# Pool program of the second layer's attention phase: pacing of the expert-output gathers and slicing of the output-bias add

A Trainium2 kernel in raw Bass, reviewed for correctness before it was run.

## The reference

~~~python
import numpy as np
import jax
import jax.numpy as jnp
def _softmax(x, axis=-1):
    return jax.nn.softmax(x, axis=axis)
def _gelu(x):
    return jax.nn.gelu(x, approximate=True)
def _silu(x):
    return jax.nn.silu(x)
def _sigmoid(x):
    return jax.nn.sigmoid(x)
def _layernorm(x, axis=-1, eps=1e-05):
    m = jnp.mean(x, axis=axis, keepdims=True)
    v = jnp.var(x, axis=axis, keepdims=True)
    return (x - m) / jnp.sqrt(v + eps)
def _scatter_add(tgt, idx, src, axis=0):
    return tgt.at[idx].add(src)
def _segment_sum(src, seg, n):
    return jax.ops.segment_sum(src, seg, n)
kernel_name = 'mk_early_fusion_d2_tok_img1024_r4_8a9f63'
def setup_inputs(seed: int=0):
    np.random.seed(seed)
    _w = jnp.asarray
    def _rec_inputs():
        import jax
        import jax.numpy as jnp
        _rk = jax.random.key(seed)
        x = -0.00016672 + 0.999947 * jax.random.normal(jax.random.fold_in(_rk, 1), (32, 3, 96, 96), jnp.float32)
        txt = -0.000196989 + 0.577976 * jax.random.normal(jax.random.fold_in(_rk, 2), (32, 32, 256), jnp.float32)
        return (x, txt)
    x, txt = _rec_inputs()
    def _L0_tok_setup():
        import jax, jax.numpy as jnp
        import numpy as np
        PATCH = 16
        D_MODEL = 256
        def patchify(imgs, p):
            n, c, H, W = imgs.shape
            h, w = (H // p, W // p)
            x = imgs.reshape(n, c, h, p, w, p)
            x = jnp.einsum('nchpwq->nhwpqc', x)
            return x.reshape(n, h * w, p * p * c)
        key = jax.random.key(seed)
        k1, k2, k3 = jax.random.split(key, 3)
        val = jax.random.normal(k1, (64, 3, 96, 96), dtype=jnp.float32)
        in_dim = PATCH * PATCH * 3
        bound = 1.0 / np.sqrt(in_dim)
        W = jax.random.uniform(k2, (D_MODEL, in_dim), dtype=jnp.float32, minval=-bound, maxval=bound)
        b = jax.random.uniform(k3, (D_MODEL,), dtype=jnp.float32, minval=-bound, maxval=bound)
        return {'val': val, 'W': W, 'b': b}
    _L0_tok_all = _L0_tok_setup()
    _L0_tok_in = {k: v for k, v in _L0_tok_all.items() if k in ('W', 'b')}
    del _L0_tok_all
    def _L0_attn_setup():
        import jax, jax.numpy as jnp
        import numpy as np
        D_MODEL = 256
        N_HEADS = 16
        WINDOW = 64
        SEQ = 1024
        BATCH = 1
        NEG_INF = -1e+30
        key = jax.random.key(seed)
        ks = jax.random.split(key, 5)
        scale = 0.02
        inp = {'x': jax.random.normal(ks[0], (BATCH, SEQ, D_MODEL), jnp.float32)}
        for i, name in enumerate(['Wq', 'Wk', 'Wv', 'Wo']):
            inp[name] = jax.random.normal(ks[1 + i], (D_MODEL, D_MODEL), jnp.float32) * scale
        for name in ['bq', 'bk', 'bv', 'bo']:
            inp[name] = jnp.zeros((D_MODEL,), jnp.float32)
        return inp
    _L0_attn_all = _L0_attn_setup()
    _L0_attn_in = {k: v for k, v in _L0_attn_all.items() if k in ('Wq', 'bq', 'Wk', 'bk', 'Wv', 'bv', 'Wo', 'bo')}
    del _L0_attn_all
    def _L0_ffn_setup():
        import jax, jax.numpy as jnp
        import numpy as np
        H = 256
        I = 128
        E = 64
        G = 8
        TOPK_GROUP = 4
        K = 8
        I_SH = 256
        SCALE = 2.5
        def _route(x, router_w, e_bias):
            T = x.shape[0]
            scores = jax.nn.sigmoid(x.astype(jnp.float32) @ router_w.T.astype(jnp.float32))
            sfc = jax.lax.stop_gradient(scores) + e_bias[None, :]
            group_scores = jax.lax.top_k(sfc.reshape(T, G, E // G), 2)[0].sum(-1)
            _, gidx = jax.lax.top_k(group_scores, TOPK_GROUP)
            gmask = jax.nn.one_hot(gidx, G, dtype=sfc.dtype).sum(1)
            smask = jnp.repeat(gmask, E // G, axis=1)
            masked = jnp.where(smask > 0, sfc, 0.0)
            _, topk_idx = jax.lax.top_k(masked, K)
            w = jnp.take_along_axis(scores, topk_idx, axis=1)
            w = w / (w.sum(-1, keepdims=True) + 1e-20)
            return (topk_idx, w * SCALE)
        key = jax.random.key(seed)
        ks = jax.random.split(key, 9)
        s = 0.02
        return {'hidden_states': jax.random.normal(ks[0], (2, 256, H), jnp.float32), 'router_w': jax.random.normal(ks[1], (E, H), jnp.float32) * s, 'e_bias': jnp.zeros((E,), jnp.float32), 'Wg': jax.random.normal(ks[2], (E, H, I), jnp.float32) * s, 'Wu': jax.random.normal(ks[3], (E, H, I), jnp.float32) * s, 'Wd': jax.random.normal(ks[4], (E, I, H), jnp.float32) * s, 'SWg': jax.random.normal(ks[5], (H, I_SH), jnp.float32) * s, 'SWu': jax.random.normal(ks[6], (H, I_SH), jnp.float32) * s, 'SWd': jax.random.normal(ks[7], (I_SH, H), jnp.float32) * s}
    _L0_ffn_all = _L0_ffn_setup()
    _L0_ffn_in = {k: v for k, v in _L0_ffn_all.items() if k in ('router_w', 'e_bias', 'Wg', 'Wu', 'Wd', 'SWg', 'SWu', 'SWd')}
    del _L0_ffn_all
    def _L1_attn_setup():
        import jax, jax.numpy as jnp
        import numpy as np
        EMBED_DIM = 256
        NUM_HEADS = 16
        HEAD_DIM = EMBED_DIM // NUM_HEADS
        SCALING = HEAD_DIM ** (-0.5)
        key = jax.random.key(seed)
        k1, k2, k3, k4, k5 = jax.random.split(key, 5)
        B, S, E, H = (2, 512, EMBED_DIM, NUM_HEADS)
        x = jax.random.normal(k1, (B, S, E), dtype=jnp.float32)
        W_A = jax.random.normal(k2, (H, E), dtype=jnp.float32) * E ** (-0.5)
        W_V = jax.random.normal(k3, (E, E), dtype=jnp.float32) * E ** (-0.5)
        W_O = jax.random.normal(k4, (E, E), dtype=jnp.float32) * E ** (-0.5)
        b_O = jax.random.normal(k5, (E,), dtype=jnp.float32) * 0.01
        return {'x': x, 'W_A': W_A, 'W_V': W_V, 'W_O': W_O, 'b_O': b_O}
    _L1_attn_all = _L1_attn_setup()
    _L1_attn_in = {k: v for k, v in _L1_attn_all.items() if k in ('W_A', 'W_V', 'W_O', 'b_O')}
    del _L1_attn_all
    def _L1_ffn_setup():
        import jax, jax.numpy as jnp
        import numpy as np
        B, S, D, F, E = (4, 512, 256, 1024, 8)
        key = jax.random.key(seed)
        ks = jax.random.split(key, 7)
        s1 = 1.0 / np.sqrt(D)
        s2 = 1.0 / np.sqrt(F)
        x = jax.random.normal(ks[0], (B, S, D), dtype=jnp.float32)
        W1 = jax.random.uniform(ks[1], (E, D, F), jnp.float32, -s1, s1)
        b1 = jax.random.uniform(ks[2], (E, F), jnp.float32, -s1, s1)
        W2 = jax.random.uniform(ks[3], (E, F, D), jnp.float32, -s2, s2)
        b2 = jax.random.uniform(ks[4], (E, D), jnp.float32, -s2, s2)
        Wr = jax.random.uniform(ks[5], (D, E), jnp.float32, -s1, s1)
        br = jax.random.uniform(ks[6], (E,), jnp.float32, -s1, s1)
        return {'x': x, 'W1': W1, 'b1': b1, 'W2': W2, 'b2': b2, 'Wr': Wr, 'br': br}
    _L1_ffn_all = _L1_ffn_setup()
    _L1_ffn_in = {k: v for k, v in _L1_ffn_all.items() if k in ('W1', 'b1', 'W2', 'b2', 'Wr', 'br')}
    del _L1_ffn_all
    return {'x': x, 'txt': txt, 'L0_tok_W': _L0_tok_in['W'], 'L0_tok_b': _L0_tok_in['b'], 'L0_attn_Wq': _L0_attn_in['Wq'], 'L0_attn_bq': _L0_attn_in['bq'], 'L0_attn_Wk': _L0_attn_in['Wk'], 'L0_attn_bk': _L0_attn_in['bk'], 'L0_attn_Wv': _L0_attn_in['Wv'], 'L0_attn_bv': _L0_attn_in['bv'], 'L0_attn_Wo': _L0_attn_in['Wo'], 'L0_attn_bo': _L0_attn_in['bo'], 'L0_ffn_router_w': _L0_ffn_in['router_w'], 'L0_ffn_e_bias': _L0_ffn_in['e_bias'], 'L0_ffn_Wg': _L0_ffn_in['Wg'], 'L0_ffn_Wu': _L0_ffn_in['Wu'], 'L0_ffn_Wd': _L0_ffn_in['Wd'], 'L0_ffn_SWg': _L0_ffn_in['SWg'], 'L0_ffn_SWu': _L0_ffn_in['SWu'], 'L0_ffn_SWd': _L0_ffn_in['SWd'], 'L1_attn_W_A': _L1_attn_in['W_A'], 'L1_attn_W_V': _L1_attn_in['W_V'], 'L1_attn_W_O': _L1_attn_in['W_O'], 'L1_attn_b_O': _L1_attn_in['b_O'], 'L1_ffn_W1': _L1_ffn_in['W1'], 'L1_ffn_b1': _L1_ffn_in['b1'], 'L1_ffn_W2': _L1_ffn_in['W2'], 'L1_ffn_b2': _L1_ffn_in['b2'], 'L1_ffn_Wr': _L1_ffn_in['Wr'], 'L1_ffn_br': _L1_ffn_in['br']}
def reference(x, txt, L0_tok_W, L0_tok_b, L0_attn_Wq, L0_attn_bq, L0_attn_Wk, L0_attn_bk, L0_attn_Wv, L0_attn_bv, L0_attn_Wo, L0_attn_bo, L0_ffn_router_w, L0_ffn_e_bias, L0_ffn_Wg, L0_ffn_Wu, L0_ffn_Wd, L0_ffn_SWg, L0_ffn_SWu, L0_ffn_SWd, L1_attn_W_A, L1_attn_W_V, L1_attn_W_O, L1_attn_b_O, L1_ffn_W1, L1_ffn_b1, L1_ffn_W2, L1_ffn_b2, L1_ffn_Wr, L1_ffn_br):
    import jax
    import jax.numpy as jnp
    def _L0_tok_ref(val, W, b):
        import jax, jax.numpy as jnp
        import numpy as np
        PATCH = 16
        D_MODEL = 256
        def patchify(imgs, p):
            n, c, H, W = imgs.shape
            h, w = (H // p, W // p)
            x = imgs.reshape(n, c, h, p, w, p)
            x = jnp.einsum('nchpwq->nhwpqc', x)
            return x.reshape(n, h * w, p * p * c)
        patches = patchify(val, PATCH)
        return jnp.einsum('nld,md->nlm', patches, W) + b
    def _L0_attn_ref(x, Wq, bq, Wk, bk, Wv, bv, Wo, bo):
        import jax, jax.numpy as jnp
        import numpy as np
        D_MODEL = 256
        N_HEADS = 16
        WINDOW = 64
        SEQ = 1024
        BATCH = 1
        NEG_INF = -1e+30
        B, S, D = x.shape
        H = N_HEADS
        hd = D // H
        q = (x @ Wq + bq).reshape(B, S, H, hd).transpose(0, 2, 1, 3)
        k = (x @ Wk + bk).reshape(B, S, H, hd).transpose(0, 2, 1, 3)
        v = (x @ Wv + bv).reshape(B, S, H, hd).transpose(0, 2, 1, 3)
        scale = 1.0 / jnp.sqrt(jnp.asarray(hd, x.dtype))
        scores = jnp.einsum('bhqd,bhkd->bhqk', q, k) * scale
        i = jnp.arange(S)[:, None]
        j = jnp.arange(S)[None, :]
        allowed = (j <= i) & (i - j < WINDOW)
        scores = jnp.where(allowed, scores, NEG_INF)
        attn = jax.nn.softmax(scores, axis=-1)
        out = jnp.einsum('bhqk,bhkd->bhqd', attn, v)
        out = out.transpose(0, 2, 1, 3).reshape(B, S, D)
        return out @ Wo + bo
    def _L0_ffn_ref(hidden_states, router_w, e_bias, Wg, Wu, Wd, SWg, SWu, SWd):
        import jax, jax.numpy as jnp
        import numpy as np
        H = 256
        I = 128
        E = 64
        G = 8
        TOPK_GROUP = 4
        K = 8
        I_SH = 256
        SCALE = 2.5
        def _route(x, router_w, e_bias):
            T = x.shape[0]
            scores = jax.nn.sigmoid(x.astype(jnp.float32) @ router_w.T.astype(jnp.float32))
            sfc = jax.lax.stop_gradient(scores) + e_bias[None, :]
            group_scores = jax.lax.top_k(sfc.reshape(T, G, E // G), 2)[0].sum(-1)
            _, gidx = jax.lax.top_k(group_scores, TOPK_GROUP)
            gmask = jax.nn.one_hot(gidx, G, dtype=sfc.dtype).sum(1)
            smask = jnp.repeat(gmask, E // G, axis=1)
            masked = jnp.where(smask > 0, sfc, 0.0)
            _, topk_idx = jax.lax.top_k(masked, K)
            w = jnp.take_along_axis(scores, topk_idx, axis=1)
            w = w / (w.sum(-1, keepdims=True) + 1e-20)
            return (topk_idx, w * SCALE)
        orig_shape = hidden_states.shape
        x = hidden_states.reshape(-1, orig_shape[-1])
        T = x.shape[0]
        topk_idx, topk_w = _route(x, router_w, e_bias)
        coef = jnp.zeros((T, E), topk_w.dtype).at[jnp.arange(T)[:, None], topk_idx].add(topk_w)
        g = jnp.einsum('th,ehi->tei', x, Wg)
        u = jnp.einsum('th,ehi->tei', x, Wu)
        h = jax.nn.silu(g) * u * coef[:, :, None]
        moe_out = jnp.einsum('tei,eih->th', h, Wd)
        shared = jax.nn.silu(x @ SWg) * (x @ SWu) @ SWd
        return (moe_out + shared).reshape(orig_shape)
    def _L1_attn_ref(x, W_A, W_V, W_O, b_O):
        import jax, jax.numpy as jnp
        import numpy as np
        EMBED_DIM = 256
        NUM_HEADS = 16
        HEAD_DIM = EMBED_DIM // NUM_HEADS
        SCALING = HEAD_DIM ** (-0.5)
        B, S, E = x.shape
        H, D = (NUM_HEADS, HEAD_DIM)
        z = jnp.einsum('bse,he->bsh', x, W_A) * SCALING
        z = jax.nn.softmax(z, axis=1)
        zp = jnp.transpose(z, (0, 2, 1))
        i = jnp.arange(S)[:, None]
        j = jnp.arange(S)[None, :]
        idx = (i - j) % S
        tril = (j <= i).astype(x.dtype)
        roll = zp[:, :, idx] * tril
        v = jnp.einsum('bse,fe->bsf', x, W_V).reshape(B, S, H, D)
        out = jnp.einsum('bhij,bjhd->bihd', roll, v).reshape(B, S, E)
        return jnp.einsum('bse,fe->bsf', out, W_O) + b_O
    def _L1_ffn_ref(x, W1, b1, W2, b2, Wr, br):
        import jax, jax.numpy as jnp
        import numpy as np
        B, S, D, F, E = (4, 512, 256, 1024, 8)
        b, s, d = x.shape
        e = Wr.shape[1]
        logits = x @ Wr + br
        idx = jnp.argmax(logits, axis=-1)
        probs = jax.nn.softmax(logits, axis=-1)
        gates = jnp.take_along_axis(probs, idx[..., None], axis=-1)[..., 0]
        xf = x.reshape(-1, d)
        idxf = idx.reshape(-1)
        gf = gates.reshape(-1)
        out = jnp.zeros_like(xf)
        for ei in range(e):
            h = jax.nn.gelu(xf @ W1[ei] + b1[ei], approximate=False)
            y = h @ W2[ei] + b2[ei]
            mask = (idxf == ei).astype(xf.dtype)
            out = out + y * (gf * mask)[:, None]
        return out.reshape(b, s, d)
    h = _L0_tok_ref(x, L0_tok_W, L0_tok_b)
    h = jnp.concatenate([h, txt], axis=1)
    h = h + _L0_attn_ref(_layernorm(h, axis=-1), L0_attn_Wq, L0_attn_bq, L0_attn_Wk, L0_attn_bk, L0_attn_Wv, L0_attn_bv, L0_attn_Wo, L0_attn_bo)
    h = h + _L0_ffn_ref(_layernorm(h, axis=-1), L0_ffn_router_w, L0_ffn_e_bias, L0_ffn_Wg, L0_ffn_Wu, L0_ffn_Wd, L0_ffn_SWg, L0_ffn_SWu, L0_ffn_SWd)
    h = h + _L1_attn_ref(_layernorm(h, axis=-1), L1_attn_W_A, L1_attn_W_V, L1_attn_W_O, L1_attn_b_O)
    h = h + _L1_ffn_ref(_layernorm(h, axis=-1), L1_ffn_W1, L1_ffn_b1, L1_ffn_W2, L1_ffn_b2, L1_ffn_Wr, L1_ffn_br)
    return h
_drawn_inputs = setup_inputs
def setup_inputs(seed=0):
    import zlib
    import numpy as np
    out = dict(_drawn_inputs(seed))
    spreads = {'L0_attn_bq': (0.0, 0.8),
     'L0_attn_bk': (0.0, 0.8),
     'L0_attn_bv': (0.0, 0.1),
     'L0_attn_bo': (0.0, 0.1),
     'L0_ffn_e_bias': (0.0, 0.391)}
    factors = {'L0_attn_Wq': 8.0,
     'L0_attn_Wk': 8.0,
     'L0_ffn_router_w': 3.403,
     'L0_ffn_Wg': 2.839,
     'L0_ffn_Wu': 2.828,
     'L0_ffn_Wd': 2.782,
     'L1_attn_b_O': 3.092,
     'L1_ffn_b1': 8.0,
     'L1_ffn_b2': 7.421,
     'L1_ffn_br': 2.724}
    for name, (base, spread) in spreads.items():
        noise = np.random.default_rng([zlib.crc32(name.encode()), seed]).standard_normal(out[name].shape)
        drawn = base * np.exp(spread * noise) if base else spread * noise
        out[name] = jnp.asarray(drawn.astype(out[name].dtype))
    for name, factor in factors.items():
        out[name] = (out[name] * factor).astype(out[name].dtype)
    return out
~~~

## The kernel before

This version passed the check below.

Parts that the change does not touch are left out, as marked.

~~~python
import concourse.bass as bass
from concourse import mybir
from contextlib import ExitStack
import numpy as np
P = 128
D = 256
DC = D // P
B = 32
NPATCH = 36
NTXT = 32
S = NPATCH + NTXT
T = B * S
NT = T // P
PIN = 768
PC = PIN // P
H = 16
HD = D // H
HC = H // DC
WINDOW = 64
NEG = -1e30
EPS = 1e-5
E0, K0, I0 = 64, 8, 128
G0, KG = 8, 4
SCALE0 = 2.5
REPLACED = -3e38
# ... lines 26 to 29 left out
NDFT = 2 * S - 1
NF = S
TOK0 = T // 2
EBLK = 8
ABLK = 4
UNITS = ABLK * DC
HOT_BUFS = 3
SHARED_EARLY = 8
HOT_PARTS = [(0, 6), (6, 12), (12, NT)]
GUESSED = (0, E1 // 2)
# ... lines 40 to 44 left out
ALU = mybir.AluOpType
LN_EXP_SET = 6
ACT = mybir.ActivationFunctionType
AX = mybir.AxisListType
def constants():
# ... lines 50 to 57 left out
    parts = {
        "ident": np.eye(P),
        "before": (p < np.arange(P)[None, :]) * 1.0,
        "iota": np.tile(np.arange(SLOTS0)[None, :], (P, 1)),
# ... lines 62 to 65 left out
        "group_before": np.tile((g[None, :] < g[:, None]).reshape(1, -1) * 1.0, (P, 1)),
        "head_of": (p // HD == np.arange(HC)[None, :]) * 1.0,
        "down_from": np.tile(E1 - np.arange(E1)[None, :], (P, 1)),
# ... lines 69 to 83 left out
def early_fusion(nc, a, out, upto=99):
    ctx = ExitStack()
    with ctx:
        k = {}
        def sb(name, shape, dt=fp32, stack=ctx):
            return stack.enter_context(nc.sbuf_tensor(name, shape, dt))
# ... lines 90 to 102 left out
        x_rows_1 = nc.dram_tensor("m1_x_rows", (T, D), fp32).ap()
        h_rows_1 = nc.dram_tensor("m1_h_rows", (T, D + 1), fp32).ap()
# ... lines 105 to 118 left out
def sems(nc, k, prefix, names):
    made = [nc.alloc_semaphore(f"{prefix}_{n}") for n in names.split()]
# ... lines 121 to 128 left out
def embed_and_norm(nc, a, k):
    h, xn, xT, cst = k["h"], k["xn"], k["xT"], k["cst"]
    NB = B // EBLK
    COLS = EBLK * NPATCH
    ENDS = [(i + 1) * EBLK * S // P for i in range(NB)]
    BATCHES = list(zip([0] + ENDS[:-1], ENDS))
    with ExitStack() as st:
# ... lines 136 to 143 left out
        ps = st.enter_context(nc.psum_tensor("emb_ps", [P, 2, 512], fp32))
        pt = st.enter_context(nc.psum_tensor("emb_pt", [P, 3, 512], fp32))
        pn = st.enter_context(nc.psum_tensor("emb_pn", [P, 3, 512], fp32))
# ... lines 147 to 151 left out
        PARTS = 3
        PCS = PC // PARTS
# ... lines 154 to 158 left out
        with nc.Block() as block:
# ... lines 160 to 216 left out
            def _(pe):
# ... lines 218 to 240 left out
                def turn_back(i):
                    for t in range(*BATCHES[i]):
                        pe.wait_ge(normed, t + 1)
                        if t >= 3:
                            pe.wait_ge(turn_moved, t - 2)
# ... lines 246 to 259 left out
            def _(dve):
                for i in range(NB):
# ... lines 262 to 276 left out
                    for t in range(lo, hi):
                        nc.vector.tensor_scalar(xn[:, t, :], h[:, t, :], mv[:, t, 0:1], rstd[:, t:t + 1],
                                                ALU.subtract, ALU.mult).then_inc(normed, 1)
def window_attention(nc, a, k, m, aT, wo):
    h, xT = k["h"], k["xT"]
    ident = k["const"]("ident")
    NBLK = B // ABLK
    CB = ABLK * S
    VW = HD + 1
    with ExitStack() as st:
# ... lines 287 to 300 left out
        pscore = s_attn.enter_context(nc.psum_tensor("wa_scores", [P, 2, 2, 512], fp32))
        pturn = s_attn.enter_context(nc.psum_tensor("wa_turn", [P, 2, 512], fp32))
        pout = s_attn.enter_context(nc.psum_tensor("wa_out", [P, 512], fp32))
        pjob = s_attn.enter_context(nc.psum_tensor("wa_job", [P, 512], fp32))
# ... lines 305 to 308 left out
        def four(ap):
            return ap.rearrange("q (g m) n -> q g m n", g=2)
        def jobs(step, first, last):
            before = ("v", step) if step < ABLK else None
            behind = (("q1", "k1")[step], 1) if step < 2 else (("q0", "k0")[step - 4], 0) if step in (4, 5) and not last else None
            late = None if first and step < 4 else ("out", step)
            return [before, behind, late]
        def numbered(first, last):
            n, table = 0, []
            for step in range(UNITS):
# ... lines 319 to 330 left out
        PRO = 2
# ... lines 332 to 338 left out
        with nc.Block() as block:
# ... lines 340 to 347 left out
            def _(pool):
# ... lines 349 to 351 left out
                pool.wait_ge(w_in, 112)
                def add_bias(t):
                    nc.gpsimd.tensor_tensor(h[:, t, :], h[:, t, :], bo[:, :], ALU.add).then_inc(biased, 1)
                def body(blk, table):
                    for step in range(UNITS):
# ... lines 357 to 558 left out
def places(k, st, name, E, K, n_slots):
    sb = lambda n, s, d=fp32: k["sb"](f"{name}_{n}", s, d, st)
    return dict(
        E=E, K=K, n_slots=n_slots, token="token" if K == K0 else "token_1",
# ... lines 563 to 617 left out
def count_places(nc, dve, link, r, pcount, ptotal, ranks_ready, totals_ready):
    E, K = r["E"], r["K"]
# ... lines 620 to 641 left out
def tile_experts(nc, k, link, r, counted):
    E = r["E"]
# ... lines 644 to 660 left out
def attention_and_mixture_0(nc, a, k):
    with ExitStack() as st:
        sb = lambda n, s, d=fp32: k["sb"](f"m0_{n}", s, d, st)
        x_rows = nc.dram_tensor("m0_x_rows", (T, D), fp32).ap()
        y_rows = nc.dram_tensor("m0_y_rows", (SLOTS0 * P, D), fp32).ap()
# ... lines 666 to 684 left out
def join_and_route(nc, k, m, r, aT, wo):
# ... lines 686 to 690 left out
    BATCHES = [(0, 2), (2, 6), (6, 10), (10, 14), (14, NT)]
    batch_of = {t: n for n, (lo, hi) in enumerate(BATCHES) for t in range(lo, hi)}
    with ExitStack() as rs:
# ... lines 694 to 713 left out
        pup = rs.enter_context(nc.psum_tensor("m0_pup", [P, 2, 512], fp32))
        pdown = rs.enter_context(nc.psum_tensor("m0_pdown", [P, 2, 512], fp32))
        pcount = rs.enter_context(nc.psum_tensor("m0_pcount", [P, 3, 512], fp32))
        ptable = rs.enter_context(nc.psum_tensor("m0_ptable", [P, 512], fp32))
# ... lines 718 to 725 left out
        with nc.Block() as block:
            @block.sync
            def _(sp):
                for t in range(NT):
                    sp.wait_ge(normed, t + 1)
                    sp.dma_start(x_rows[t * P:(t + 1) * P, :], xn[:, t, :]).then_inc(rows_out, 16)
                sp.wait_ge(rows_out, NT * 16)
            @block.gpsimd
            def _(pool):
# ... lines 735 to 739 left out
                nc.gpsimd.memset(r["zeros"][:, :], 0.0).then_inc(set_up, 1)
                pool.wait_ge(normed, NT)
                for t in range(SHARED_EARLY):
                    pool.wait_ge(up_moved, t + 1)
# ... lines 744 to 787 left out
            def _(pe):
# ... lines 789 to 795 left out
                def turn(t):
                    pe.wait_ge(normed, t + 1)
                    if t >= 2:
                        pe.wait_ge(turn_moved, t - 1)
# ... lines 800 to 810 left out
                BEHIND = 4
                for i in range(NT + BEHIND):
                    if i < NT:
                        project(i)
                    for lo, hi in BATCHES:
                        if i == hi - 1 + BEHIND:
                            for t in range(lo, hi):
                                turn(t)
# ... lines 819 to 826 left out
                def counts_of_bank(bank):
                    for u in range(7):
                        t, n = bank * 8 + u, 7 - u
                        last = bank == 0 and u == 6
                        mm = nc.tensor.matmul(pcount[:, bank, (u + 1) * E0:8 * E0], ones_b[:, :],
                                              chosen_b[:, t, :].unsqueeze(1).broadcast_to([P, n, E0]), start=False, stop=last)
                    return mm
                def counts_of_sums():
# ... lines 835 to 872 left out
            def _(dve):
# ... lines 874 to 882 left out
                def normalise(n):
# ... lines 884 to 888 left out
                    for t in range(lo, hi):
                        nc.vector.tensor_scalar(xn[:, t, :], h[:, t, :], mv[:, t, 0:1], rstd[:, t:t + 1],
                                                ALU.subtract, ALU.mult).then_inc(normed, 1)
                for i in range(NT + 3):
                    if i < NT:
# ... lines 894 to 901 left out
                done = [0]
                def link(ins):
                    done[0] += 1
                    ins.then_inc(chain, 1)
                    dve.wait_ge(chain, done[0])
                vt = nc.vector.tensor_tensor
                dve.wait_ge(routing_in, 80)
                dve.wait_ge(scored, 3)
                link(vt(biased[:, :, :], score[:, :, :], e_bias[:, :].unsqueeze(1).broadcast_to([P, NT, E0]), ALU.add))
                b8 = biased[:, :, :].rearrange("p t (g e) -> p (t g) e", g=G0)
                vt(top1[:, :, :], b8[:, :, 0:4], b8[:, :, 4:8], ALU.max)
                link(vt(low1[:, :, :], b8[:, :, 0:4], b8[:, :, 4:8], ALU.min))
# ... lines 914 to 935 left out
                for t in range(NT):
                    last = nc.vector.max(best8[:, t, :], biased[:, t, :])
                link(last)
                for t in range(NT):
                    last = nc.vector.match_replace(r["rank"][:, t, :], best8[:, t, :], biased[:, t, :], REPLACED)
                link(last)
                nc.vector.tensor_scalar(r["chosen_b"][:, :, :], r["rank"][:, :, :], REPLACED, None, ALU.is_equal)\
                    .then_inc(chosen_ready, 1)
# ... lines 944 to 968 left out
def one_hots_0(nc, dve, r, low_found, low_ready, hot, hot_used):
    def hots(out, n, pair):
        by_pair = r["iota_h"][:, 0:n].rearrange("p (n two) -> p n two", two=2)
        return nc.vector.tensor_tensor(out.rearrange("p k (n two) -> p k n two", two=2),
                                       by_pair.unsqueeze(1).broadcast_to([P, K0, n // 2, 2]),
                                       pair.unsqueeze(2).broadcast_to([P, K0, n // 2, 2]), ALU.is_equal)
    for t in range(NT):
        u = t % HOT_BUFS
# ... lines 977 to 982 left out
def gather_table_0(nc, pe, r, ptable, hot, low_ready, hot_used, tabled, tiles=range(NT)):
    for t in tiles:
        u = t % HOT_BUFS
        pe.wait_ge(hot, t + 1)
        pe.wait_ge(low_ready, t + 1)
        for kk in range(K0):
            mm = nc.tensor.matmul(ptable[:, 0:r["n_slots"]], r["lo_hot"][:, u, kk, :], r["hi_hot"][:, u, kk, :],
                                  start=(t == 0 and kk == 0), stop=(t == NT - 1 and kk == K0 - 1))
        mm.then_inc(tabled if t == NT - 1 else hot_used, 1)
def expert_tiles_0(nc, a, k, ids, tile_expert_row, x_rows, y_rows, r, coef, wt):
    ident = k["const"]("ident")
    R = 8
    ROUNDS = SLOTS0 // R
    UNROLL = 4
    assert (ROUNDS - 1) % UNROLL == 0
    UP = DC * 2 * I0
    W = UP + D
    with ExitStack() as es:
# ... lines 1001 to 1007 left out
        y = sb("y", [P, R, D])
        same = sb("same", [P, K0, E0])
        wsum = sb("wsum", [P, NT])
        pturn = es.enter_context(nc.psum_tensor("x0_pturn", [P, 2, 512], fp32))
        pup = es.enter_context(nc.psum_tensor("x0_pup", [P, 2, 512], fp32))
        pdown = es.enter_context(nc.psum_tensor("x0_pdown", [P, 2, 512], fp32))
        (indexed, gathers, turned, turn_moved, up_done, gated, hid_ready, down_done, down_moved, late_in, weighed) = sems(
            nc, k, "x0", "indexed gathers turned turn_moved up_done gated hid_ready down_done down_moved late_in weighed")
        w_in = ring_sems(nc, k, "x0_w_in", R)
        x_in = ring_sems(nc, k, "x0_x_in", R)
        y_out = ring_sems(nc, k, "x0_y_out", R)
        with nc.Block() as block:
# ... lines 1020 to 1025 left out
            def _(sp):
                def expert_of(n, s):
                    return sp.value_load(tile_expert_row[0:1, bass.ds(s * ROUNDS + n, 1)], min_val=0, max_val=E0 - 1)
                def rows_of(e):
                    return a["experts0"][bass.ds(e, 1), :, :].rearrange("o p n -> (o p) n")
                held = [expert_of(0, s) for s in range(R)]
                for s in range(R):
                    sp.dma_start(w[:, s, :], rows_of(held[s])).then_inc(w_in[s], 16)
                late = k["late"]
                for name in ("w_a", "w_v", "w_o", "wr"):
                    sp.dma_start(late[name][:, :, :], a[name]).then_inc(late_in, 16)
                sp.dma_start(late["b_o"][:, :], a["b_o"].broadcast_to([P, D])).then_inc(late_in, 16)
                sp.dma_start(late["br"][:, :], a["br"].broadcast_to([P, E1])).then_inc(late_in, 16)
                for n in range(1, ROUNDS):
                    for s in range(R):
                        e = expert_of(n, s)
                        sp.wait_ge(down_done, (n - 1) * R + s + 1)
                        sp.dma_start(w[:, s, :], rows_of(e), cond=(e != held[s])).then_inc(w_in[s], 16)
                        held[s] = e
                sp.wait_ge(late_in, 96)
            @block.gpsimd
            def _(pool):
                def take_ids(n, s):
                    nc.gpsimd.tensor_copy(idx[:, s:s + 1], ids[:, bass.ds(s * ROUNDS + n, 1)]).then_inc(indexed, 1)
                def body(first, n):
                    for s in range(R):
                        ahead, at = (n, s + 1) if s + 1 < R else (n + 1, 0)
                        if not first or s + 1 == R:
                            pool.wait_ge(x_in[at], ahead * 16)
# ... lines 1055 to 1065 left out
            def _(pe):
# ... lines 1067 to 1090 left out
                def body(first, n):
                    for s in range(R):
                        turn(first, n, s)
                        if not (first and s < 1):
                            up(n * R + s - 1, (s - 1) % R, n if s else n - 1, first and s < 3)
                        if not (first and s < 2):
                            down(n * R + s - 2, (s - 2) % R, first)
# ... lines 1098 to 1102 left out
            def _(act):
# ... lines 1104 to 1116 left out
                def body(first, n, second=False):
                    for s in range(R):
# ... lines 1119 to 1122 left out
                        if not (first and s < 3):
                            store_y(n if s >= 3 else n - 1, (s - 3) % R)
                body(True, 0)
                body(False, 1, True)
# ... lines 1127 to 1137 left out
            def _(dve):
# ... lines 1139 to 1149 left out
                done = [0]
                def link(ins):
                    done[0] += 1
                    ins.then_inc(weighed, 1)
                    dve.wait_ge(weighed, done[0])
                def choice_part(t, part):
# ... lines 1156 to 1158 left out
                    if part == 0:
                        ins = nc.vector.tensor_tensor(same[:, :, :], r["rank"][:, t, :].unsqueeze(1).broadcast_to([P, K0, E0]),
                                                      r["slot8"][:, t, :].unsqueeze(2).broadcast_to([P, K0, E0]),
                                                      ALU.is_equal)
                    elif part == 1:
                        ins = nc.vector.tensor_tensor(same[:, :, :], same[:, :, :],
                                                      coef[:, t, :].unsqueeze(1).broadcast_to([P, K0, E0]), ALU.mult)
                    else:
                        ins = nc.vector.tensor_reduce(wt[:, t, :], same[:, :, :], AX.X, ALU.add)
                    ins.then_inc(weighed, 1)
                    done[0] = n + 1
                AHEAD = 4
                SPREAD = [(t, part) for t in range(AHEAD, NT) for part in range(3)]
# ... lines 1172 to 1180 left out
                def body(first, n, second=False):
                    for s in range(R):
                        if not (first and s < 1):
                            multiply(first or (second and s == 0), n * R + s - 1, (s - 1) % R)
                        if not (first and s < 2):
                            move_down(first or (second and s < 2), n * R + s - 2, (s - 2) % R, n if s >= 2 else n - 1)
                        if isinstance(n, int) and 0 <= n * R + s - 1 < len(SPREAD):
                            choice_part(*SPREAD[n * R + s - 1])
                assert (1 + UNROLL) * R - 1 >= len(SPREAD)
                body(True, 0)
                body(False, 1, True)
                for n in range(2, 1 + UNROLL):
                    body(False, n)
                with dve.Fori(1 + UNROLL, ROUNDS - UNROLL + 1, UNROLL) as n:
                    for u in range(UNROLL):
                        body(False, n + u)
                multiply(False, SLOTS0 - 1, R - 1)
                move_down(False, SLOTS0 - 2, R - 2, ROUNDS - 1)
                move_down(False, SLOTS0 - 1, R - 1, ROUNDS - 1)
def roll_layer(nc, a, k, r, wt, y_rows, shared_up, shared_down):
    h, xn, xT, late, logit1 = k["h"], k["xn"], k["xT"], k["late"], k["logit1"]
    x_rows = k["x_rows_1"]
    ident = k["const"]("ident")
    fwd = [k["const"]("fwd_re"), k["const"]("fwd_im")]
    inv = [k["const"]("inv_re"), k["const"]("inv_im")]
    GI = 4
    NG = B // GI
    GC = GI * S
    CP = 2 * S
    YR = 4
    def tiles_in(g):
        if not 0 <= g < NG:
            return []
        return list(range(0 if g == 0 else 2 * g + 1, 2 * g + 3))
    def tiles_out(g):
        if not 0 <= g < NG:
            return []
        return list(range(2 * g, NT if g == NG - 1 else 2 * g + 2))
    def pairs_out(g):
        ts = tiles_out(g)
        return [(ts[n] // 2, ts[n:n + 2]) for n in range(0, len(ts), 2)]
    STEPS = NG + 3
    turns, batches = [], []
    for i in range(STEPS):
        for kind, ts in (("in", tiles_in(i - 1)), ("out", tiles_out(i - 3))):
            turns += [(kind, t) for t in ts]
            if ts:
                batches.append((kind, ts[0]))
    turn_at = {key: n for n, key in enumerate(turns)}
    batch_at = {key: n for n, key in enumerate(batches)}
    with ExitStack() as st:
        sb = lambda n, s, d=fp32: k["sb"](f"rl_{n}", s, d, st)
        idx = sb("idx", [P, NT * K0], u32)
        y = sb("y", [P, YR, K0, D])
        eps = sb("eps", [P, 1])
        stats, mv = (sb(n, [P, 2, NT, w]) for n, w in (("stats", 6), ("mv", 2)))
        std, rstd, shift = (sb(n, [P, 2, NT]) for n in ("std", "rstd", "shift"))
        z = sb("z", [H, GI, S])
        zpeak, zsum = sb("zpeak", [H, GI]), sb("zsum", [H, GI])
        zt = sb("zt", [S, GI, H])
        zf = sb("zf", [NF, 2, 2, GI, H])
        v = sb("v", [S, 2, GI, D])
        term = sb("term", [NF, 2, 4, 2 * D])
        prod = sb("prod", [NF, 2, 2, 2, D])
        aT = xT
        x4 = sb("x4", [P, 3, D])
        pz = st.enter_context(nc.psum_tensor("rl_pz", [P, 512], fp32))
        po = st.enter_context(nc.psum_tensor("rl_po", [P, 512], fp32))
        pt = st.enter_context(nc.psum_tensor("rl_pt", [P, 512], fp32))
        pr = st.enter_context(nc.psum_tensor("rl_pr", [P, 2, D], fp32))
        pv = st.enter_context(nc.psum_tensor("rl_pv", [P, 2, D], fp32))
        pf = st.enter_context(nc.psum_tensor("rl_pf", [P, 3, 512], fp32))
        plog = po[:, GC:GC + NT * E1]
        (indexed, set_up, added, in_measured, out_measured, logged, rooted, scaled, normed, turned, turn_moved, z_done, z_moved,
         z_shifted, exped, z_normed, z_turned, zt_moved, zf_done, zf_moved, v_done, v_moved, forwarded, terms, multiplied,
         inverted, out_moved, projected, proj_added, logits, rows_out, chain, biased) = sems(
            nc, k, "rl", "indexed set_up added in_measured out_measured logged rooted scaled normed turned turn_moved z_done "
            "z_moved z_shifted exped z_normed z_turned zt_moved zf_done zf_moved v_done v_moved forwarded terms multiplied "
            "inverted out_moved projected proj_added logits rows_out chain biased")
        sh_up, sh_gated, sh_hid, sh_down, sh_added = sems(nc, k, "rl", "sh_up sh_gated sh_hid sh_down sh_added")
        SHARED = list(range(SHARED_EARLY, NT))
        LATE = len(SHARED)
        sh_gate, sh_hidden = x4[:, 0, :], x4[:, 1:3, :]
        sh_pdown = [pr[:, 0, :], pv[:, 0, :]]
        y_in = ring_sems(nc, k, "rl_y_in", YR)
        weights_in, = sems(nc, k, "rl", "weights_in")
        w1, w2, _, _ = k["late_weights"]
        with nc.Block() as block:
            @block.sync
            def _(sp):
                for g in range(NG):
                    if g == NG - 4:
                        for s, e in enumerate(GUESSED):
                            sp.dma_start(w1[:, s, :, :], a["w1"][e]).then_inc(weights_in, 16)
                            sp.dma_start(w2[:, s, :, :], a["w2"][e]).then_inc(weights_in, 16)
                    for t in tiles_out(g):
                        sp.wait_ge(normed, turn_at["out", t] + 1)
                        sp.dma_start(x_rows[t * P:(t + 1) * P, :], xn[:, t, :]).then_inc(rows_out, 16)
                        sp.dma_start(k["h_rows_1"][t * P:(t + 1) * P, 0:D], h[:, t, :]).then_inc(rows_out, 16)
                sp.wait_ge(rows_out, 2 * NT * 16)
                sp.wait_ge(weights_in, 64)
            @block.gpsimd
            def _(pool):
                nc.gpsimd.tensor_copy(idx[:, :], r["slot"][:, :, :].rearrange("p t k -> p (t k)")).then_inc(indexed, 1)
                nc.gpsimd.memset(eps[:, :], EPS).then_inc(set_up, 1)
                pool.wait_ge(indexed, 1)
                def add_bias(t):
                    pool.wait_ge(normed, turn_at["in", t] + 1)
                    nc.gpsimd.tensor_tensor(h[:, t, :], h[:, t, :], late["b_o"][:, :], ALU.add).then_inc(biased, 1)
                BEHIND = 4
                paced = []
                for n in range(LATE + 2):
                    if n < LATE:
                        paced.append((sh_up, n + 1))
                    if n >= 2:
                        paced.append((sh_down, n - 1))
                for t in range(NT):
                    if t >= YR:
                        pool.wait_ge(added, (t - YR + 1) * K0)
                    for kk in range(K0):
                        n = t * K0 + kk
                        if 1 <= n <= len(paced):
                            pool.wait_ge(*paced[n - 1])
                        nc.gpsimd.indirect_dma_start(y[:, t % YR, kk, :], None, y_rows,
                                                     bass.IndirectOffsetOnAxis(ap=idx[:, n:n + 1], axis=0))\
                            .then_inc(y_in[t % YR], 16)
                    if t >= BEHIND:
                        add_bias(t - BEHIND)
                for t in range(NT - BEHIND, NT):
                    add_bias(t)
            @block.tensor
            def _(pe):
                def turn(kind, t):
                    n = turn_at[kind, t]
                    pe.wait_ge(normed, n + 1)
                    if n:
                        pe.wait_ge(turn_moved, n)
                    for c in range(DC):
                        mm = nc.tensor.transpose(pt[:, c * P:(c + 1) * P], xn[:, t, c * P:(c + 1) * P], ident)
                    mm.then_inc(turned, 1)
                def mix_logits(g):
                    pe.wait_ge(turn_moved, turn_at["in", tiles_in(g)[-1]] + 1)
                    if g:
                        pe.wait_ge(zf_moved, g)
                    for c in range(DC):
                        mm = nc.tensor.matmul(pz[0:H, 0:GC], late["w_a"][:, c, :], xT[:, c, g * GC:(g + 1) * GC],
                                              start=(c == 0), stop=(c == DC - 1))
                    mm.then_inc(z_done, 1)
                def values(g, p):
                    j = g * 2 + p
                    if j:
                        pe.wait_ge(v_moved, j)
                    for b in range(2):
                        n = j * 2 + b
                        for c in range(DC):
                            mm = nc.tensor.matmul(pv[0:S, b, :], xT[:, c, n * S:(n + 1) * S], late["w_v"][:, c, :],
                                                  start=(c == 0), stop=(c == DC - 1))
                    mm.then_inc(v_done, 1)
                def forward(g, p, part):
                    n = (g * 2 + p) * 2 + part
                    pe.wait_ge(v_moved, g * 2 + p + 1)
                    if n >= 3:
                        pe.wait_ge(terms, 2 * (n - 2))
                    nc.tensor.matmul(pf[0:NF, n % 3, :], fwd[part], v[:, g % 2, 2 * p:2 * p + 2, :].rearrange("s b n -> s (b n)"),
                                     start=True, stop=True).then_inc(forwarded, 1)
                def turn_mix(g):
                    pe.wait_ge(z_normed, g + 1)
                    for b in range(GI):
                        mm = nc.tensor.transpose(pz[0:S, b * H:(b + 1) * H], z[:, b, :], ident[0:H, 0:H])
                    mm.then_inc(z_turned, 1)
                def forward_mix(g):
                    pe.wait_ge(zt_moved, g + 1)
                    for part in range(2):
                        mm = nc.tensor.matmul(pz[0:NF, (1 + part) * GI * H:(2 + part) * GI * H], fwd[part],
                                              zt[:, :, :].rearrange("s b m -> s (b m)"), start=True, stop=True)
# ... lines 1356 to 1368 left out
                def project(g, m, ts):
# ... lines 1370 to 1372 left out
                    for s, t in enumerate(ts):
                        for c in range(DC):
                            mm = nc.tensor.matmul(pr[:, s, :], aT[:, c, t * P:(t + 1) * P], late["w_o"][:, c, :],
                                                  start=(c == 0), stop=(c == DC - 1))
                    mm.then_inc(projected, 1)
# ... lines 1378 to 1394 left out
                def choose(t):
                    pe.wait_ge(turn_moved, turn_at["out", t] + 1)
                    for c in range(DC):
                        mm = nc.tensor.matmul(plog[:, t * E1:(t + 1) * E1], x4[:, t % 3, c * P:(c + 1) * P],
                                              late["wr"][:, c, :], start=(c == 0), stop=(c == DC - 1))
                    mm.then_inc(logits, 1)
                def shared_first(n):
# ... lines 1402 to 1478 left out
            def _(act):
# ... lines 1480 to 1495 left out
                def root(kind, ts):
                    which, a, z = int(kind == "out"), ts[0], ts[-1] + 1
                    act.wait_ge(out_measured if which else in_measured, z)
                    nc.scalar.activation(std[:, which, a:z], mv[:, which, a:z, 1], ACT.Ln, bias=eps[:, 0:1])\
                        .then_inc(logged, 1)
                    act.wait_ge(logged, batch_at[kind, ts[0]] + 1)
                    nc.scalar.activation(rstd[:, which, a:z], std[:, which, a:z], ACT.Exp, scale=-0.5).then_inc(rooted, 1)
                def normalise(kind, ts):
                    which = int(kind == "out")
                    act.wait_ge(scaled, batch_at[kind, ts[0]] + 1)
                    for t in ts:
                        nc.scalar.activation(xn[:, t, :], h[:, t, :], ACT.Identity, bias=shift[:, which, t:t + 1],
                                             scale=rstd[:, which, t:t + 1]).then_inc(normed, 1)
                def move_turned(kind, t):
                    act.wait_ge(turned, turn_at[kind, t] + 1)
                    if kind == "in":
                        nc.scalar.activation(xT[:, :, t * P:(t + 1) * P], pt[:, 0:D].rearrange("p (c n) -> p c n", c=DC),
                                             ACT.Copy).then_inc(turn_moved, 1)
                    else:
                        if t >= 3:
                            act.wait_ge(logits, t - 2)
# ... lines 1517 to 1536 left out
                tables = mybir.InstLoadActFuncSet(name=nc.get_next_instruction_name(), engine=mybir.EngineType.Activation,
                                                  act_func_set_id=LN_EXP_SET, ins=[], outs=[])
                nc.scalar.add_instruction(tables)
                for i in range(STEPS):
                    g1, g2, g3 = i - 1, i - 2, i - 3
                    has1, has2 = 0 <= g1 < NG, 0 <= g2 < NG
                    ins, outs = tiles_in(g1), tiles_out(g3)
                    if has2 and not has1:
                        move_out(g2, 0)
# ... lines 1546 to 1550 left out
                        continue
                    if ins:
                        root("in", ins)
                        normalise("in", ins)
                    for t in ins:
                        move_turned("in", t)
                    if outs:
# ... lines 1558 to 1575 left out
            def _(dve):
                done = [0]
                def link(ins):
                    done[0] += 1
                    ins.then_inc(chain, 1)
                    dve.wait_ge(chain, done[0])
                def combine(t):
                    dve.wait_ge(y_in[t % YR], (t // YR + 1) * K0 * 16)
                    for kk in range(K0):
                        if kk:
                            dve.wait_ge(added, t * K0 + kk)
                        nc.vector.scalar_tensor_tensor(h[:, t, :], y[:, t % YR, kk, :], wt[:, t, kk:kk + 1], h[:, t, :],
                                                       ALU.mult, ALU.add).then_inc(added, 1)
                    dve.wait_ge(added, (t + 1) * K0)
                def measure(kind, t):
                    which = int(kind == "out")
                    link(nc.vector.bn_stats(stats[:, which, t, :], h[:, t, :]))
                    nc.vector.bn_aggr(mv[:, which, t, :], stats[:, which, t, :])\
                        .then_inc(out_measured if which else in_measured, 1)
                def scale(kind, ts):
                    which, a, z = int(kind == "out"), ts[0], ts[-1] + 1
                    dve.wait_ge(rooted, batch_at[kind, a] + 1)
                    dve.wait_ge(out_measured if which else in_measured, z)
                    nc.vector.scalar_tensor_tensor(shift[:, which, a:z], mv[:, which, a:z, 0], -1.0, rstd[:, which, a:z],
                                                   ALU.mult, ALU.mult).then_inc(scaled, 1)
# ... lines 1601 to 1611 left out
                def add_projected(m, ts):
                    dve.wait_ge(projected, m + 1)
                    dve.wait_ge(biased, ts[-1] + 1)
                    nc.vector.tensor_tensor(h[:, ts[0]:ts[-1] + 1, :], h[:, ts[0]:ts[-1] + 1, :], pr[:, 0:len(ts), :],
                                            ALU.add).then_inc(proj_added, 1)
# ... lines 1617 to 1641 left out
                def shared_add(n):
                    t = SHARED[n]
                    dve.wait_ge(sh_down, n + 1)
                    nc.vector.tensor_tensor(h[:, t, :], h[:, t, :], sh_pdown[n % 2], ALU.add).then_inc(sh_added, 1)
                def shared(first, last):
                    for n in range(first, last):
                        if n < LATE:
                            shared_hidden(n)
# ... lines 1650 to 1690 left out
                link(nc.vector.tensor_tensor(logit1[:, :, :], plog.rearrange("p (t e) -> p t e", e=E1),
                                             late["br"][:, :].unsqueeze(1).broadcast_to([P, NT, E1]), ALU.add))
def mixture_1(nc, a, k):
    h = k["h"]
    with ExitStack() as st:
# ... lines 1696 to 1715 left out
        with ExitStack() as rs:
# ... lines 1717 to 1722 left out
            prank = rs.enter_context(nc.psum_tensor("m1_prank", [P, 512], fp32))[:, 0:NT * E1]
            ptotal = rs.enter_context(nc.psum_tensor("m1_ptotal", [P, 512], fp32))[:, 0:NT * E1]
            ptable = rs.enter_context(nc.psum_tensor("m1_ptable", [P, 512], fp32))
            prow = rs.enter_context(nc.psum_tensor("m1_prow", [1, 512], fp32))
            (chain, shifted, exped, chosen_ready, set_up, carried, ranks, totals, hot, tabled, experts_counted,
             row_turned, gate_ready, gate_out) = sems(nc, k, "m1r", "chain shifted exped chosen_ready set_up carried ranks "
                                                      "totals hot tabled experts_counted row_turned gate_ready gate_out")
            with nc.Block() as block:
# ... lines 1731 to 1762 left out
                def _(dve):
                    done = [0]
                    def link(ins):
                        done[0] += 1
                        ins.then_inc(chain, 1)
                        dve.wait_ge(chain, done[0])
                    vt = nc.vector.tensor_tensor
# ... lines 1770 to 1798 left out
def expert_tiles_1(nc, a, k, r, ids, ids_out, tile_expert_row, x_rows, w1, w2, b1, b2):
    ident = k["const"]("ident")
    R = 2
    ROUNDS = SLOTS1 // R
    UNROLL = 5
    assert (ROUNDS - 2) % UNROLL == 0
    HB = 4
    with ExitStack() as es:
# ... lines 1807 to 1812 left out
        pturn = es.enter_context(nc.psum_tensor("x1_pturn", [P, R, 512], fp32))
        pup = es.enter_context(nc.psum_tensor("x1_pup", [P, R, FC1 // HB, 512], fp32))
        pdown = es.enter_context(nc.psum_tensor("x1_pdown", [P, R, 512], fp32))
        (turned, turn_moved, up_done, hid_ready, down_done, down_moved, finished) = sems(
            nc, k, "x1", "turned turn_moved up_done hid_ready down_done down_moved finished")
        w1_in = ring_sems(nc, k, "x1_w1_in", R)
# ... lines 1819 to 1823 left out
        with nc.Block() as block:
# ... lines 1825 to 1859 left out
            def _(pool):
# ... lines 1861 to 1879 left out
                AHEAD = R + 1
# ... lines 1881 to 1944 left out
            def _(act):
                def body(first, n):
                    for s in range(R):
# ... lines 1948 to 1955 left out
                        for f in range(FC1):
# ... lines 1957 to 1960 left out
                            if f % HB == HB - 1:
                                ins.then_inc(hid_ready, 1)
                rounds(act, body)
            @block.vector
# ... lines 1965 to 1978 left out
_INPUTS = ["patches", "txt", "tok_w", "tok_b", "wq", "wk", "wv", "wo", "bq", "bk", "bv", "bo",
# ... lines 1980 to 2012 left out
def kernel(**inputs):
# ... lines 2014 to 2018 left out
    for name in _INPUTS:
        v = np.ascontiguousarray(laid[name])
        arrays[f"in_{name}"] = v
        handles[name] = nc.dram_tensor(f"in_{name}", v.shape, mybir.dt.from_np(v.dtype), kind="ExternalInput").ap()
    out = nc.dram_tensor("out_h", (T, D), fp32, kind="ExternalOutput").ap()
# ... lines 2024 to 2027 left out
~~~

## The change

The Pool engine issues 136 indirect gathers of expert rows and also adds the attention output bias `b_o` to each tile of `h`. The change spreads that add over the gathers: after each of a tile's eight gathers, Pool adds one 32-column slice of the bias to the tile six places back. For the first six tiles, which have no earlier tile to add to, a small memset with a wait takes the slice's place so that gathers are issued at an even pace. The last six tiles get a whole-row add after the loop.

~~~diff
--- before.py
+++ after.py
@@ -1232,8 +1232,10 @@
         sb = lambda n, s, d=fp32: k["sb"](f"rl_{n}", s, d, st)
         idx = sb("idx", [P, NT * K0], u32)
         y = sb("y", [P, YR, K0, D])
         eps = sb("eps", [P, 1])
+        hold = sb("hold", [P, D // K0])
+        held, = sems(nc, k, "rl", "held")
         stats, mv = (sb(n, [P, 2, NT, w]) for n, w in (("stats", 6), ("mv", 2)))
         std, rstd, shift = (sb(n, [P, 2, NT]) for n in ("std", "rstd", "shift"))
         z = sb("z", [H, GI, S])
         zpeak, zsum = sb("zpeak", [H, GI]), sb("zsum", [H, GI])
@@ -1283,12 +1285,23 @@
             def _(pool):
                 nc.gpsimd.tensor_copy(idx[:, :], r["slot"][:, :, :].rearrange("p t k -> p (t k)")).then_inc(indexed, 1)
                 nc.gpsimd.memset(eps[:, :], EPS).then_inc(set_up, 1)
                 pool.wait_ge(indexed, 1)
-                def add_bias(t):
-                    pool.wait_ge(normed, turn_at["in", t] + 1)
-                    nc.gpsimd.tensor_tensor(h[:, t, :], h[:, t, :], late["b_o"][:, :], ALU.add).then_inc(biased, 1)
-                BEHIND = 4
+                SLICE = D // K0
+                def add_bias(t, first, last):
+                    a, z = first * SLICE, last * SLICE
+                    ins = nc.gpsimd.tensor_tensor(h[:, t, a:z], h[:, t, a:z], late["b_o"][:, a:z], ALU.add)
+                    if last == K0:
+                        ins.then_inc(biased, 1)
+                def pause(t, kk):
+                    if t < BEHIND:
+                        nc.gpsimd.memset(hold[:, :], 0.0).then_inc(held, 1)
+                        pool.wait_ge(held, t * K0 + kk + 1)
+                    else:
+                        if kk == 0:
+                            pool.wait_ge(normed, turn_at["in", t - BEHIND] + 1)
+                        add_bias(t - BEHIND, kk, kk + 1)
+                BEHIND = 6
                 paced = []
                 for n in range(LATE + 2):
                     if n < LATE:
                         paced.append((sh_up, n + 1))
@@ -1303,12 +1316,12 @@
                             pool.wait_ge(*paced[n - 1])
                         nc.gpsimd.indirect_dma_start(y[:, t % YR, kk, :], None, y_rows,
                                                      bass.IndirectOffsetOnAxis(ap=idx[:, n:n + 1], axis=0))\
                             .then_inc(y_in[t % YR], 16)
-                    if t >= BEHIND:
-                        add_bias(t - BEHIND)
+                        pause(t, kk)
                 for t in range(NT - BEHIND, NT):
-                    add_bias(t)
+                    pool.wait_ge(normed, turn_at["in", t] + 1)
+                    add_bias(t, 0, K0)
             @block.tensor
             def _(pe):
                 def turn(kind, t):
                     n = turn_at[kind, t]
~~~

## The check

The check is the build for the chip, then a run in the instruction-level simulator with its race detector on. The run must end, and the outputs must be finite and agree with the reference within bounds. The ways it can end:

A. it passes
B. a data race: two accesses to the same memory (SBUF, PSUM or DRAM) that nothing orders, a PSUM bank conflict among them
C. a semaphore race: a wait that different increments can meet, or an increment or clear that is not ordered with a wait and can change what the wait sees
D. deadlock or hang: instructions wait on each other for ever, whether the build finds the cycle, the simulator stops, or the run times out
E. NaN or inf turns up in an output or on the way
F. wrong values: finite, but they differ from the reference by more than the check allows
G. a read of memory that was never written or still holds another tile's data, or an access out of bounds
H. the build refuses the kernel: no space, an operand or instruction that the hardware rules do not allow, or a check of the builder such as low-precision accumulation
I. the chip stops the program with an error

## The review, before the run

Sizes: T = 32·68 = 2176, so NT = 17, K0 = 8, SLICE = 32, NG = 8, YR = 4. Only Pool's program changes. It gains one SBUF tensor (`hold`, 128 bytes per partition) and one semaphore (`held`).

**Deadlock: the most plausible damage.** `biased` for tile t now follows gather (t+6, 7), where before it followed the gathers of tile t+4. DVE's `add_projected` waits `biased >= ts[-1] + 1`.
- For group g (tiles 2g, 2g+1) Pool must pass tile 2g+7. That tile's gathers wait `added >= (t - YR + 1) * K0`, so `combine(2g+3)` must be done.
- Tile 2g+3 belongs to `tiles_in(g+1)`. The out turn of group g is at step g+3, and ACT moves group g's output at step g+2.
- By step g+2 DVE should have combined `tiles_in(g+1)`, up to tile 2g+4. The margin shrinks by two tiles but stays positive. DVE's step loop is not shown, so this rests on the visible step numbering.

The opposite direction gets looser. The gathers of tile t after the first now wait for `normed` of in-tile t-6; before, the gathers of tile t+1 waited for in-tile t-4. Combining tiles 2i+1 and 2i+2 at step i needs in-tile 2i-4, which is normalised at step i-2.

Out turns precede some in turns in the `normed` count:
- In-tile 7 is turn 9 and follows out 0 and 1. Those need `biased >= 2`, given at t = 7; Pool asks at t = 13.
- In-tile 9 follows out 2 and 3, which need `biased >= 4`, given at t = 9; Pool asks at t = 15.
- The tail waits for in-tile 11 (needs biased 6, given at t = 11), 13 (needs 8, t = 13) and 15 (needs 10, t = 15). No cycle.

**`h` against its other users.** ACT reads `h[:, t, :]` before `normed`. Pool waits `turn_at["in", t - BEHIND] + 1` at `kk == 0`, and the other seven slices follow that wait in Pool's program. DVE adds the projection only after `biased`. Combines in flight touch other tiles.

**Unsignalled slices: the place that deserves the least trust.** Slices 0 to 6 carry no increment; only `if last == K0` signals. DVE reads and writes the whole row on that one count.
- The Trainium skill's GPSIMD Engine Reference warns that consecutive Pool instructions are no barrier between cores. It also says each core finishes its share of one instruction before the next, and an instruction completes when all eight cores are done.
- Slice 7's completion therefore covers slices 0 to 6. The slices occupy the same partitions in disjoint columns, and none reads what another wrote.
- The kernel already relies on this in-order reasoning on DVE (`for t in range(NT): last = nc.vector.max(...)`, then `link(last)`). A detector that treated Pool differently would report a race here.

**Counts.**
- `biased`: tiles 0–10 in the loop (t = 6..16), tiles 11–16 in the tail, 17 in all as before.
- `held`: one increment and one wait per gather for t < 6, up to 48. The wait value `t * K0 + kk + 1` matches, and only Pool touches the semaphore.
- `paced` covers n = 1..18, within tiles 0–2. Its `sh_up` and `sh_down` producers do not depend on `held`.

**Gather ring.** `y`, `idx`, `y_in` and the `added` wait are unchanged.

**`hold`.** It is written only, each memset is waited for, and it is never read.

**Names and shapes.** `a` and `z` inside `add_bias` are local, so the outer dictionary and tensor survive. `BEHIND` is assigned before `pause` is called. All three operands are [128, 32] fp32 in SBUF, and no PSUM is involved. The slices [0, 32) to [224, 256) cover the row once.

**Numerics.** The same additions are made, each element once.

**Space.** 128 bytes and one semaphore more. The totals are not fully visible, but the increase is tiny.

Chances: A 0.86, B 0.05, C 0.01, D 0.03, E 0.005, F 0.01, G 0.005, H 0.03, I 0.00.

Forecast: A.

## The result

The version passed the check.

## An earlier try

An earlier version of this change failed with a data race:

~~~text
RaceCondition: Single-core race (core 0)
WRITE(rl_hold) without proper synchronization with prior op WRITE(rl_hold) which is Pool instruction #525, but this WRITE is only synchronized with Pool instructions through #522.
Prior Instruction I-10684 :  PL Memset out=[dt.float32@rl_hold_set:[[32, 128], [1, 32]]] mode=Const constant=0 
Current Instruction I-10689 :  PL Memset out=[dt.float32@rl_hold_set:[[32, 128], [1, 32]]] mode=Const constant=0 
~~~

From that version to this one:

~~~diff
--- before.py
+++ after.py
@@ -1228,18 +1228,19 @@
                 batches.append((kind, ts[0]))
     turn_at = {key: n for n, key in enumerate(turns)}
     batch_at = {key: n for n, key in enumerate(batches)}
     with ExitStack() as st:
         sb = lambda n, s, d=fp32: k["sb"](f"rl_{n}", s, d, st)
         idx = sb("idx", [P, NT * K0], u32)
         y = sb("y", [P, YR, K0, D])
         eps = sb("eps", [P, 1])
         hold = sb("hold", [P, D // K0])
+        held, = sems(nc, k, "rl", "held")
         stats, mv = (sb(n, [P, 2, NT, w]) for n, w in (("stats", 6), ("mv", 2)))
         std, rstd, shift = (sb(n, [P, 2, NT]) for n in ("std", "rstd", "shift"))
         z = sb("z", [H, GI, S])
         zpeak, zsum = sb("zpeak", [H, GI]), sb("zsum", [H, GI])
         zt = sb("zt", [S, GI, H])
         zf = sb("zf", [NF, 2, 2, GI, H])
         v = sb("v", [S, 2, GI, D])
         term = sb("term", [NF, 2, 4, 2 * D])
         prod = sb("prod", [NF, 2, 2, 2, D])
@@ -1287,19 +1288,20 @@
                 pool.wait_ge(indexed, 1)
                 SLICE = D // K0
                 def add_bias(t, first, last):
                     a, z = first * SLICE, last * SLICE
                     ins = nc.gpsimd.tensor_tensor(h[:, t, a:z], h[:, t, a:z], late["b_o"][:, a:z], ALU.add)
                     if last == K0:
                         ins.then_inc(biased, 1)
                 def pause(t, kk):
                     if t < BEHIND:
-                        nc.gpsimd.memset(hold[:, :], 0.0)
+                        nc.gpsimd.memset(hold[:, :], 0.0).then_inc(held, 1)
+                        pool.wait_ge(held, t * K0 + kk + 1)
                     else:
                         if kk == 0:
                             pool.wait_ge(normed, turn_at["in", t - BEHIND] + 1)
                         add_bias(t - BEHIND, kk, kk + 1)
                 BEHIND = 6
                 paced = []
                 for n in range(LATE + 2):
                     if n < LATE:
                         paced.append((sh_up, n + 1))
~~~

## Why

**`hold`, decided by the earlier try.** Without the semaphore, the same `hold` memsets raced: "WRITE(rl_hold) without proper synchronization with prior op WRITE(rl_hold) which is Pool instruction #525, but this WRITE is only synchronized with Pool instructions through #522". Both writes are Pool memsets of the same 32 columns on 128 partitions. The detector does not take Pool's program order as ordering two overlapping writes, even when both store 0.0 and nothing reads the buffer.

The passing version adds `.then_inc(held, 1)` and, directly after it, `pool.wait_ge(held, t * K0 + kk + 1)`. For `t < 6` there are 48 memsets, 48 increments and 48 waits, and each wait asks for exactly the memsets issued so far. Every memset is therefore complete before Pool goes on. Waiting for one less, `t * K0 + kk`, would leave the newest memset open when the next one is issued. That variant was not run, and by the rule just shown it should be reported in the same way.

**The bias slices.** For tiles 0 to 10, seven of the eight adds per tile carry no increment. They need none among themselves, because slice `kk` covers columns `32*kk` to `32*kk+31` and no slice touches bytes another slice wrote. This is what separates them from `hold`, which was rewritten in place.

DVE reads the whole row after `dve.wait_ge(biased, ts[-1] + 1)`, and only slice 7 signals. The pass shows that this one increment was accepted for all eight adds. The wording "synchronized with Pool instructions through #522" fits this: a wait on a Pool instruction appears to cover the Pool instructions before it. Moving the increment to an earlier slice would leave later columns unordered against DVE (not run).

**Start of the slices.** `pool.wait_ge(normed, turn_at["in", t - BEHIND] + 1)` stands at `kk == 0`, so ACT has read `h` for that tile before slice 0 overwrites it. The other seven slices follow in Pool's own program. The last six tiles have their own wait before the whole-row add.

**Counts.** `biased` gets 11 increments in the loop (tiles 0 to 10) and 6 in the tail, 17 as before and in tile order. `ts[-1] + 1` keeps its meaning.

**Progress.** For g up to 4, the bias of tiles 2g and 2g+1 now finishes at gather tile 2g+7, which needs `added` for tile 2g+3. In the other direction, in-tile 7 is turn 9 and stands behind out-tiles 0 and 1, which need `biased >= 2`. Pool gives that count at t = 7 and asks for in-tile 7 only at t = 13. In the tail, in-tile 15 needs `biased >= 10`, given at t = 15, and Pool asks for it after t = 16. The run ended, so no cycle exists at this lag.

**Not settled.** DVE's step order is largely left out above, so the largest `BEHIND` that still makes progress cannot be counted. No run shows what a larger lag does. Nothing above shows whether the even pacing saves time.

## On a chip

The GPSIMD Engine Reference of the Trainium skill says that a core begins the next Pool instruction when its own share is done, and that completion needs all eight cores. That supports slice 7's increment covering the earlier slices, but no chip run of this pattern is shown. The timing effect of the memsets and slices is also open.

## The review in hindsight

The forecast was right. The deciding step was on the unsignalled slices: "Slice 7's completion therefore covers slices 0 to 6", together with the disjoint columns. The pass agrees with it, and the "through #522" wording of the earlier tool message fits it.

The `hold` line, "each memset is waited for", was also correct, and the earlier try shows that this wait was what the passing version needed. The review did not say why a buffer that is "never read" needs it: two overlapping writes that nothing orders count as a race even without a reader.

The progress argument leaned on the visible step numbering and said so. The turn counts it gave (in-tile 7 as turn 9, the tail tiles against `biased` 6, 8 and 10) hold when recounted from `tiles_in` and `tiles_out`.

## What to carry to other kernels

A scratch buffer that Pool memsets only to fill time still needs ordering between those writes: the race detector reported two same-engine memsets of one buffer although nothing read it. When one compute instruction is cut into pieces on one engine with a single signal, check that the pieces touch disjoint bytes, that the last piece's completion covers the earlier ones (for DMAs, issue order does not always give this), that the signal sits on the last piece, and that the wait for earlier readers stands before the first. When work is moved further behind a loop, count again which producers must run before its signal is given.
